# A change to a kernel

A Trainium2 kernel in raw Bass. Each change is traced through the code before it is run; then its result is given, and at the end why.

## The inputs

From the reference program:

~~~python
kernel_name = 'mk_perceiver_d2_seqx_r4_f1c90a'
~~~

The reference program's inputs, by name, type and shape:

~~~text
x: float32 [8, 64, 512]
ctx_1024: float32 [8, 1601, 256]
mask_BxS2_bf1: bool [8, 1601]
L0_xattn_Wq: float32 [512, 512]
L0_xattn_bq: float32 [512]
L0_xattn_Wk: float32 [256, 512]
L0_xattn_bk: float32 [512]
L0_xattn_Wv: float32 [256, 512]
L0_xattn_bv: float32 [512]
L0_xattn_Wkv_dca: float32 [256, 1024]
L0_xattn_bkv_dca: float32 [1024]
L0_xattn_qn_w: float32 [32]
L0_xattn_qn_b: float32 [32]
L0_xattn_kn_w: float32 [32]
L0_xattn_kn_b: float32 [32]
L0_xattn_kn_dca_w: float32 [32]
L0_xattn_kn_dca_b: float32 [32]
L0_xattn_Wo: float32 [512, 512]
L0_xattn_bo: float32 [512]
L0_attn_W_Q: float32 [16, 128, 512]
L0_attn_W_K: float32 [16, 128, 512]
L0_attn_W_V: float32 [16, 128, 512]
L0_attn_W_O: float32 [16, 512, 128]
L0_ffn_gate_w: float32 [8, 512]
L0_ffn_w_up: float32 [1408, 512]
L0_ffn_w_gate: float32 [1408, 512]
L0_ffn_w_down: float32 [512, 1408]
L0_ffn_up_A: float32 [8, 16, 512]
L0_ffn_up_B: float32 [8, 1408, 16]
L0_ffn_gate_A: float32 [8, 16, 512]
L0_ffn_gate_B: float32 [8, 1408, 16]
L0_ffn_down_A: float32 [8, 16, 1408]
L0_ffn_down_B: float32 [8, 512, 16]
L1_xattn_Wq: float32 [512, 2048]
L1_xattn_Wk: float32 [256, 1024]
L1_xattn_Wv: float32 [256, 1024]
L1_xattn_Wo: float32 [2048, 512]
L1_attn_w_qkv: float32 [2560, 512]
L1_attn_w_o: float32 [512, 2048]
L1_ffn_w_up: float32 [1024, 512]
L1_ffn_w_down: float32 [512, 1024]
~~~

## The kernel

This version passes the check below. Parts that the changes do not touch are left out, as marked.

~~~python
from contextlib import ExitStack
import numpy as np
import concourse.bass as bass
import concourse.mybir as mybir
F32 = mybir.dt.float32
F32R = mybir.dt.float32r
BF16 = mybir.dt.bfloat16
U8 = mybir.dt.uint8
U32 = mybir.dt.uint32
ALU = mybir.AluOpType
ACT = mybir.ActivationFunctionType
AX = mybir.AxisListType
P = 128
B, S, D = 8, 64, 512
T = B * S // P
# ... lines 16 to 19 left out
FULL = KEYS // P
BIG = 1.0e30
LN_EPS = 1e-5
def spread(ap, n):
    return ap.unsqueeze(2).broadcast_to([ap.shape[0], ap.shape[1], n])
class Stage:
# ... lines 26 to 39 left out
class Bank:
# ... lines 41 to 51 left out
class Schedule:
# ... lines 53 to 56 left out
    def add(self, name, bank):
# ... lines 58 to 61 left out
        bank, n = self.place[part, name]
# ... lines 63 to 71 left out
class Link:
    def __init__(self, st, name):
        self.sem, self.n = st.sem(name), 0
    def __call__(self, eng, ins):
        ins.then_inc(self.sem, 1)
        self.n += 1
        eng.wait_ge(self.sem, self.n)
class NormTranspose:
    def __init__(self, st, c, ps, banks=(0, 1), transposed=True):
# ... lines 81 to 90 left out
    def vector(self, v):
        c = self.c
        for t in range(T + 1):
            if t < T:
                v.bn_stats(self.stats[:, t, :], c.X[:, t, :]).then_inc(self.stats_done, 1)
# ... lines 96 to 98 left out
        for t in range(T):
            v.wait_ge(self.rstd_done, 2 * t + 2)
            v.tensor_scalar(c.xn[:, t, :], c.X[:, t, :], self.meanvar[:, t, 0:1], self.rstd[:, t:t + 1],
                            ALU.subtract, ALU.mult).then_inc(self.xn_done, 1)
    def gpsimd(self, g):
        for t in range(T):
            rstd = self.rstd[:, t:t + 1]
            g.wait_ge(self.meanvar_done, t + 1)
            g.tensor_scalar(rstd, self.meanvar[:, t, 1:2], LN_EPS, None, ALU.add).then_inc(self.rstd_done, 1)
# ... lines 108 to 126 left out
def load_x(nc, c, x):
    with Stage(nc, "load") as st:
        loaded = st.sem("loaded")
        with nc.Block() as block:
            @block.sync
            def _(sp):
                sp.dma_start(c.X[:, :, :], x.rearrange("b s d -> (b s) d").rearrange("(t p) d -> p t d", p=P)
# ... lines 134 to 139 left out
def store_x(nc, c, out):
    with Stage(nc, "store") as st:
        stored = st.sem("stored")
        with nc.Block() as block:
            @block.sync
            def _(sp):
                sp.dma_start(out.rearrange("b s d -> (b s) d").rearrange("(t p) d -> p t d", p=P), c.X[:, :, :]
                             ).then_inc(stored, 16)
                sp.wait_ge(stored, 16)
class SmallSoftmax:
    def __init__(self, st, scale, mask, groups=T, keys=P):
        self.scale, self.mask, self.groups, self.keys = scale, mask, groups, keys
        self.logits = [st.sb(f"logits{i}", [P, groups, keys]) for i in range(2)]
        self.probs = [st.sb(f"probs{i}", [P, groups, keys]) for i in range(2)]
        self.rowmax = st.sb("rowmax", [P, 2, groups])
        self.rowsum = st.sb("rowsum", [P, 2, groups])
        self.scores_ready = st.sem("scores_ready")
        self.masked = st.sem("masked")
        self.max_done = st.sem("max_done")
        self.shifted = st.sem("shifted")
        self.exp_done = st.sem("exp_done")
        self.sum_done = st.sem("sum_done")
        self.inverse_done = st.sem("inverse_done")
        self.probs_ready = st.sem("probs_ready")
        self.probs_flipped = st.sem("probs_flipped")
    def vector_before_exp(self, v, bank, par, n, released=None):
        L = self.logits[par]
        v.wait_ge(self.scores_ready, n + 1)
        v.tensor_tensor(L[:, :, :], bank.rearrange("p (t k) -> p t k", t=self.groups), self.mask, ALU.add
                        ).then_inc(self.masked, 1)
        v.wait_ge(self.masked, n + 3)
        if released is not None:
            v.sem_inc(released, 1)
        v.tensor_reduce(self.rowmax[:, par, :], L[:, :, :], AX.X, ALU.max).then_inc(self.max_done, 1)
        v.wait_ge(self.max_done, n + 1)
        v.tensor_tensor(L[:, :, :], L[:, :, :], spread(self.rowmax[:, par, :], self.keys), ALU.subtract
                        ).then_inc(self.shifted, 1)
    def scalar_exp(self, act, par, n):
        act.wait_ge(self.shifted, n + 1)
        act.wait_ge(self.probs_flipped, n + 1)
        act.activation(self.probs[par][:, :, :], self.logits[par][:, :, :], ACT.Exp, scale=self.scale
                       ).then_inc(self.exp_done, 1)
    def vector_after_exp(self, v, par, n):
        R = self.probs[par]
        v.wait_ge(self.exp_done, n + 1)
        v.tensor_reduce(self.rowsum[:, par, :], R[:, :, :], AX.X, ALU.add).then_inc(self.sum_done, 1)
        v.wait_ge(self.sum_done, n + 1)
        v.reciprocal(self.rowsum[:, par, :], self.rowsum[:, par, :]).then_inc(self.inverse_done, 1)
# ... lines 188 to 193 stand in the diff
MAIN0 = KEYS - DCA
TAIL0 = MAIN0 - FULL * P
KT = FULL + 1
QK_EPS = 1e-6
SCALE0 = HD0 ** -0.5
TILES = 2 * KT
def key_slot(par, n, life):
    place, runs = (TILES * par + n) % (2 * TILES), 2 * TILES // life
    longer = 2 * TILES % runs
    if place < longer * (life + 1):
        return place % (life + 1)
    return (place - longer * (life + 1)) % life
def lagged(part, n, lag):
    t = n - lag
    return None if t >= TILES or t < 0 and part == "first" else t
def half_at(part, n, step):
    for f in (-2, -1, 0, 1):
        if n == KT * f + step and not (f < 0 and part == "first"):
            return f
    return None
def cross_attention_0(nc, c, d):
    with Stage(nc, "x0") as st:
        ps = st.psum()
        qT = st.sb("qT", [P, HG0, B * S])
        wkv = [st.sb(f"wkv{i}", [P, CC, 2, 2, 8 * HD0], F32R) for i in range(2)]
# ... lines 219 to 235 left out
def x0_queries_and_side_keys(nc, c, d, ps, qT, wkv, bk, kn, ctxT, load_context):
    with Stage(nc, "x0a") as st:
# ... lines 238 to 250 left out
        mask = st.sb("mask", [P, 2 * DCA])
# ... lines 252 to 259 left out
        sm = SmallSoftmax(st, SCALE0, mask[:, :].unsqueeze(1).broadcast_to([P, 4 * T, 2 * DCA]), 4 * T, 2 * DCA)
# ... lines 261 to 286 left out
        with nc.Block() as block:
            @block.sync
            def _(sp):
# ... lines 290 to 301 left out
                for j in range(4):
                    rows = slice(32 * j, 32 * j + 32)
                    for tile, w, bias in ((qn, d["L0_xattn_qn_w"], d["L0_xattn_qn_b"]), (kn, d["L0_xattn_kn_w"], d["L0_xattn_kn_b"]),
                                          (sn, d["L0_xattn_kn_dca_w"], d["L0_xattn_kn_dca_b"])):
                        for i, a in enumerate((w, bias)):
                            sp.dma_start(tile[rows, i:i + 1], a.rearrange("(p a) -> p a", a=1)).then_inc(loaded_m, 16)
                sp.dma_start(mask[:, :], c.tables["side_mask"]).then_inc(loaded_mask, 16)
                load_context(sp, d["ctx_1024"][0])
            @block.gpsimd
            def _(g):
# ... lines 312 to 322 left out
                for i in range(T + 1):
                    g.wait_ge(sums, i + 1)
                    g.tensor_scalar(hrstd[:, i, :], hstat[:, i, :], 1.0 / HD0, QK_EPS, ALU.mult, ALU.add
# ... lines 326 to 335 left out
            def _(v):
                ln.vector(v)
                def center(i):
# ... lines 339 to 345 left out
                    v.tensor_tensor(flat, ps[:, QUERY_BANKS[i], :], bq[:, :] if i < T else bside[:, :], ALU.add
                                    ).then_inc(bank_read, 1)
                    v.wait_ge(bank_read, i + 1)
                    vec(v, v.tensor_reduce(hstat[:, i, :], hb[:, :, :], AX.X, ALU.add))
                    vec(v, v.tensor_scalar(hstat[:, i, :], hstat[:, i, :], 1.0 / HD0, None, ALU.mult))
                    v.tensor_tensor(hb[:, :, :], hb[:, :, :], spread(hstat[:, i, :], HD0), ALU.subtract
                                    ).then_inc(centered, 1)
                def squares_sum(i):
                    v.wait_ge(squared, i + 1)
                    v.tensor_reduce(hstat[:, i, :], squares[:, :, :], AX.X, ALU.add).then_inc(sums, 1)
                def scale(i):
                    v.wait_ge(rstd, 2 * i + 2)
                    v.tensor_tensor(heads[i % 2][:, :, :], heads[i % 2][:, :, :], spread(hrstd[:, i, :], HD0), ALU.mult
# ... lines 359 to 386 left out
                v.tensor_tensor(vbias[:, 2, :], vbias[:, 0, :], vbias[:, 1, :], ALU.add).then_inc(bias_done, 1)
# ... lines 388 to 393 left out
            def _(pe):
                pe.sem_inc(sm.probs_flipped, 2)
                pe.sem_inc(sm.masked, 2)
# ... lines 397 to 438 left out
                def scores(g):
                    pe.wait_ge(sm.masked, g + 1)
# ... lines 441 to 443 left out
                    mm.then_inc(sm.scores_ready, 1)
                def flip(g):
                    pe.wait_ge(sm.probs_ready, g + 1)
# ... lines 447 to 452 left out
                    mm.then_inc(sm.probs_flipped, 1)
# ... lines 454 to 473 left out
            def _(act):
                ln.scalar(act)
                for i in range(T + 2):
# ... lines 477 to 486 left out
                    if 1 <= i <= T:
                        j = i - 1
                        act.wait_ge(flipped, j + 1)
                        act.activation(qT[:, :, j * P:(j + 1) * P], ps[:, j % 2, :].rearrange("p (g n) -> p g n", g=HG0),
                                       ACT.Identity, scale=qn[:, 0:1], bias=qn[:, 1:2]).then_inc(scaled, 1)
                act.wait_ge(flipped, T + 1)
                act.wait_ge(zeroed, 2)
                for j in range(4):
                    rows = slice(32 * j, 32 * j + 32)
                    act.activation(kside[rows, :, :, 32 * j:32 * j + 32],
                                   ps[rows, T % 2, :].rearrange("p (g t n) -> p g t n", g=HG0, t=T), ACT.Identity,
                                   scale=sn[rows, 0:1], bias=sn[rows, 1:2]).then_inc(scaled, 1)
# ... lines 499 to 506 left out
                def tail(g):
                    act.wait_ge(sm.probs_flipped, g + 3)
# ... lines 509 to 522 left out
def x0_main_attention(nc, c, d, ps, qT, wkv, bk, kn, ctxT, y, load_context, y_loaded, load_output):
    with Stage(nc, "x0b") as st:
# ... lines 525 to 543 left out
        rowmax = st.sb("rowmax", [P, 2, 4])
# ... lines 545 to 547 left out
        total = [c.xT[:, 2 + f, :] for f in range(2)]
# ... lines 549 to 589 left out
        begun, scored, kept, max_done = st.sem("begun"), st.sem("scored"), st.sem("kept"), st.sem("max_done")
        shifted, exp_done, summed, pv_done = st.sem("shifted"), st.sem("exp_done"), st.sem("summed"), st.sem("pv_done")
# ... lines 592 to 607 left out
        with nc.Block() as block:
# ... lines 609 to 615 left out
            def _(pe):
# ... lines 617 to 687 left out
                def step(part, seq, n):
# ... lines 689 to 694 left out
                    if f is not None:
                        pe.wait_ge(rowmax_done, 3 * (2 * seq + f) + 3)
                        if not (part == "first" and f == 0):
                            pe.wait_ge(shifted, TILES * seq + KT * f)
# ... lines 699 to 735 left out
                    if f is not None:
                        bank, nth = place["maxima", 2 * seq + f]
                        pe.wait_ge(kv_free[bank], nth + 1)
                        pe.wait_ge(max_done, (KT - 1) * (2 * seq + f + 1))
# ... lines 740 to 746 left out
                    if t is not None:
                        half, kt = (t % TILES) // KT, t % KT
                        m = size(kt)
                        pe.wait_ge(exp_done, TILES * seq + (t + 1))
# ... lines 751 to 764 left out
            def _(g_):
                def deviations(seq, half, j):
# ... lines 767 to 771 left out
                    ins = g_.tensor_tensor(r, r, c.minus_half[:, 0:8].unsqueeze(1).broadcast_to([P, whole, 8]), ALU.pow)
                    if whole < n:
                        r = krstd[0:TAIL0, half, FULL, :]
                        ins = g_.tensor_tensor(r, r, c.minus_half[0:TAIL0, 0:8], ALU.pow)
                    ins.then_inc(rstd_done, 1)
                def step(part, seq, n):
                    t = lagged(part, n, LAG_SUB)
                    if t is not None and t % KT and not (part == "last" and t >= LATE):
# ... lines 780 to 787 left out
                        g_.wait_ge(exp_done, TILES * seq + (t + 1))
                        g_.sem_inc(apart, 1)
                        g_.tensor_tensor(total[half][0:m, :], old, src, ALU.add).then_inc(summed, 1)
# ... lines 791 to 793 left out
                steps(lambda e: deviations(0, e[1], e[2]) if e[0] == "T" else None, step)
            @block.vector
            def _(v):
# ... lines 797 to 810 left out
                v.tensor_scalar(headkn[:, :], headsum[:, :], kn[:, 1:2], None, ALU.mult).then_inc(ready, 1)
                for bank in KV_BANKS:
                    v.sem_inc(kv_free[bank], 1)
                def take(seq, e):
# ... lines 815 to 824 left out
                    if e[0] == "T":
# ... lines 826 to 829 left out
                        ins = v.tensor_scalar(krstd[:, half, t0:t0 + whole, :],
                                              ps[:, bank, 0:32 * whole].rearrange("p (t h) -> p t h", h=32)[:, :, 0:8],
                                              1.0 / HD0, QK_EPS, ALU.mult, ALU.add)
                        if whole < n:
                            ins = v.tensor_scalar(krstd[0:TAIL0, half, FULL, :], ps[0:TAIL0, bank, 32 * whole:32 * whole + 8],
                                                  1.0 / HD0, QK_EPS, ALU.mult, ALU.add)
                        ins.then_inc(w_done, 1)
                        v.wait_ge(w_done, 8 * seq + (4 * half + j + 1))
                        v.sem_inc(kv_free[bank], 1)
                def step(part, seq, n):
                    t = lagged(part, n, LAG_SUB)
                    if t is not None:
# ... lines 842 to 846 left out
                        v.tensor_tensor(slot, slot, ps[0:m, M_BANK, :], ALU.subtract).then_inc(shifted, 1)
                    t = lagged(part, n, LAG_SUB + 1)
                    if part == "last" and t is not None and t >= LATE:
                        m = size(t % KT)
                        v.wait_ge(exp_done, TILES * seq + (t + 1))
# ... lines 852 to 855 left out
                    if f is not None:
# ... lines 857 to 859 left out
                        v.tensor_reduce(inv, four(ps[:, bank, :]), AX.X, ALU.add).then_inc(rowsum_done, 1)
                        v.wait_ge(rowsum_done, 2 * (2 * seq + f) + 1)
                        v.sem_inc(kv_free[bank], 1)
                        v.reciprocal(inv, inv).then_inc(rowsum_done, 1)
                    if n < TILES:
# ... lines 865 to 874 left out
                        v.tensor_tensor(slot.rearrange("p (h s) -> p h s", s=S),
                                        ps[0:m, S_BANKS[(TILES * seq + n) % len(S_BANKS)], :].rearrange("p (h s) -> p h s", s=S),
                                        spread(krstd[0:m, half, kt, :], S), ALU.mult).then_inc(kept, 1)
                        if kt:
# ... lines 879 to 882 left out
                            else:
                                v.wait_ge(max_done, (KT - 1) * (2 * seq + half) + (kt - 1))
                            v.tensor_tensor(run[half][0:m, :], before, slot, ALU.max).then_inc(max_done, 1)
                    f = half_at(part, n, 13)
                    if f is not None:
                        top, q = rowmax[:, f % 2, :], qshift[:, 8 * seq + 4 * f:8 * seq + 4 * f + 4]
                        v.wait_ge(max_flipped, 2 * seq + f + 1)
                        bank = place["maxima", 2 * seq + f][0]
                        v.tensor_reduce(top, four(ps[:, bank, :]), AX.X, ALU.max).then_inc(rowmax_done, 1)
                        v.wait_ge(rowmax_done, 3 * (2 * seq + f) + 1)
                        v.sem_inc(kv_free[bank], 1)
                        v.tensor_tensor(top, top, q, ALU.add).then_inc(rowmax_done, 1)
                        v.wait_ge(rowmax_done, 3 * (2 * seq + f) + 2)
                        v.tensor_tensor(top, top, q, ALU.subtract).then_inc(rowmax_done, 1)
                    f = half_at(part, n, 31)
                    if f is not None:
# ... lines 899 to 901 left out
                        for j in range(4):
                            rows = slice(32 * j, 32 * j + 32)
                            part_of = ps[rows, bank, :].rearrange("p (g h n) -> p g h n", g=2, h=4)[:, :, j, :]
                            ins = v.tensor_tensor(osb[rows, :, :], osb[rows, :, :], part_of, ALU.mult)
                        ins.then_inc(normed, 1)
# ... lines 907 to 910 left out
                        v.tensor_tensor(o, osb[:, :, :], o, ALU.add).then_inc(added, 1)
# ... lines 912 to 915 left out
            def _(act):
                def take(seq, e):
# ... lines 918 to 925 left out
                    if e[0] == "K":
                        _, half, j, g = e
                        k0, n = keys_of(j)
                        bias = kbias[:, 2 * half + g:2 * half + g + 1]
                        act.wait_ge(kv_full[bank], nth + 1)
                        act.activation(kT[:, g, k0:k0 + n], src[:, 0:n], ACT.Identity, bias=bias).then_inc(k_done, 1)
                        act.wait_ge(w_made, 8 * seq + (4 * half + j + 1))
                        act.activation(sq[g][:, 0:n], src[:, 0:n], ACT.Square, bias=bias).then_inc(sq_done, 1)
# ... lines 934 to 956 left out
                for hp in range(2):
                    for bp in range(2):
                        src = ps[64 * bp:64 * bp + 64, M_BANK, 0:16 * T].rearrange("p (t k a) -> p t k a", t=T, a=2)
                        dst = qshift[64 * hp:64 * hp + 64, :].rearrange("p (t a k) -> p t a k", t=T, a=2)
                        ins = act.activation(dst[:, :, bp, :], src[:, :, :, hp], ACT.Copy)
                ins.then_inc(prepared, 1)
                act.wait_ge(prepared, 2)
                def place_queries(seq, half):
                    for j in range(4):
                        rows = slice(32 * j, 32 * j + 32)
                        act.activation(qbd[rows, 2 * half:2 * half + 2, S * j:S * j + S],
                                       qT[rows, 2 * half:2 * half + 2, seq * S:seq * S + S], ACT.Identity,
                                       scale=kn[rows, 0:1]).then_inc(q_placed, 1)
                act.wait_ge(ready, 1)
                place_queries(0, 0)
                def step(part, seq, n):
# ... lines 973 to 986 left out
                    if t is not None:
                        m = size(t % KT)
                        slot = ring[0:m, slot_of(seq, t), :]
                        act.wait_ge(shifted, TILES * seq + (t + 1))
                        act.activation(slot, slot, ACT.Exp, scale=SCALE0).then_inc(exp_done, 1)
# ... lines 992 to 994 left out
def x0_output(nc, c, d, ps, ctxT, wo, bo, wo_loaded):
    with Stage(nc, "x0c") as st:
        projected, biased = st.sem("projected"), st.sem("biased")
        with nc.Block() as block:
# ... lines 999 to 1007 left out
            def _(v):
                v.wait_ge(wo_loaded, 32)
                for t in range(T):
                    v.tensor_tensor(c.X[:, t, :], c.X[:, t, :], bo[:, :], ALU.add).then_inc(biased, 1)
# ... lines 1012 to 1015 left out
HA, HDA = 16, 128
def self_attention_0(nc, c, d):
    with Stage(nc, "a0") as st:
# ... lines 1019 to 1030 left out
        causal = st.sb("causal", [P, P])
        ln = NormTranspose(st, c, ps)
        sm = SmallSoftmax(st, HDA ** -0.5, causal[:, :].unsqueeze(1).broadcast_to([P, T, P]))
# ... lines 1034 to 1045 left out
        def window(h, text):
            return [(h + {"W": 1, "N": -1, "F": -1, "V": -1, "O": -2}.get(w[0], 0), w[0], int(w[1:] or 0))
                    for w in text.split()]
# ... lines 1049 to 1081 left out
        with nc.Block() as block:
            @block.sync
            def _(sp):
# ... lines 1085 to 1090 left out
                for u in range(2):
                    load_qkv(u, slice(u, u + 1))
                    load_out(u, slice(u, u + 1))
                    if u == 0:
                        sp.dma_start(causal[:, :], c.tables["causal"]).then_inc(mask_loaded, 16)
# ... lines 1096 to 1242 left out
E, R, HF = 8, 16, 1408
HT = HF // P
ALPHA = 2.0
# ... lines 1246 to 1255 left out
def ffn_routing(nc, c, d, ps, cb, mk, a0, ad, bdT):
    with Stage(nc, "fr") as st:
# ... lines 1258 to 1265 left out
        logits = st.sb("logits", [P, T, E])
        top = st.sb("top", [P, T, 8])
# ... lines 1268 to 1282 left out
        with nc.Block() as block:
# ... lines 1284 to 1339 left out
            def _(act):
# ... lines 1341 to 1351 left out
                act.activation(pairT[:, 0, :], pairT[:, 0, :], ACT.Exp).then_inc(exp_out, 1)
            @block.vector
            def _(v):
# ... lines 1355 to 1357 left out
                for t in range(T):
                    ins = v.max(top[:, t, :], logits[:, t, :])
                vec(v, ins)
                for t in range(T):
                    ins = v.max_index(where[:, t, :], top[:, t, :], logits[:, t, :])
                vec(v, ins)
                v.tensor_copy(pair[:, 0, :, :], top[:, :, 0:2]).then_inc(pairs_ready, 1)
# ... lines 1365 to 1370 left out
                v.tensor_tensor(gates, gates, spread(gmax[:, :], S), ALU.subtract).then_inc(exp_in, 1)
# ... lines 1372 to 1374 left out
                v.tensor_tensor(gates, gates, spread(gsum[:, :], S), ALU.mult).then_inc(gates_ready, 1)
                v.wait_ge(loaded, 80)
                for s in range(2):
                    v.wait_ge(spread_ready, s + 1)
                    ins = v.tensor_scalar(mk[s][:, :], ps[:, (2, 5)[s], :], expert[:, :], ALPHA, ALU.is_equal, ALU.mult)
                vec(v, ins)
                v.wait_ge(a_ready, 2)
                for k in range(2):
                    v.tensor_tensor(a0[k][:, :], ps[:, 3 + k, :], mk[0][:, :], ALU.mult)
                    ins = v.tensor_tensor(a1[k][:, :], ps[:, 3 + k, :], mk[1][:, :], ALU.mult)
# ... lines 1385 to 1390 left out
def ffn_hidden(nc, c, d, ps, cb, mk, a0, ad, bdT):
    with Stage(nc, "fh") as st:
# ... lines 1393 to 1425 left out
        U, G, LOW = ps[:, 2, :], ps[:, 3, :], (ps[:, 4, :], ps[:, 5, :])
        def window(off, text):
            return [(off + {"W": 1, "w": 1, "L": 1, "l": 1, "A": -1}.get(w[0], 0), w[0], int(w[1:] or 0))
                    for w in text.split()]
# ... lines 1430 to 1464 left out
        with nc.Block() as block:
# ... lines 1466 to 1546 left out
            def _(act):
# ... lines 1548 to 1551 left out
                for s, ins in enumerate((a0, ad)):
                    for k in range(2):
                        act.activation(low_in[s][k][0][:, :], ins[k][:, :], ACT.Copy).then_inc(x_hi, 1)
# ... lines 1555 to 1587 left out
            def _(v):
# ... lines 1589 to 1597 left out
                def body(part, i, first):
                    for off, op, k in plan(part):
# ... lines 1600 to 1614 left out
                        if op == "G":
                            v.wait_ge(silu_done, 2 * h + k + 3)
                            v.wait_ge(g_ready, 2 * h + k + 1)
                            v.tensor_tensor(prod[k], silu[k], G, ALU.mult).then_inc(prod_done, 1)
                            v.wait_ge(prod_done, 2 * h + k + 3)
                            v.tensor_tensor(ch[u][k], prod[k], cb[k][:, :], ALU.mult).then_inc(ch_done, 1)
# ... lines 1621 to 1629 left out
                for s in range(2):
                    ins = v.tensor_tensor(low[s][:, :], LOW[s], mk[s][:, :], ALU.mult)
                ins.then_inc(zeroed, 1)
                v.wait_ge(zeroed, 2)
                v.tensor_tensor(low[0][:, :], low[0][:, :], low[1][:, :], ALU.add).then_inc(low_done, 1)
# ... lines 1635 to 1661 left out
def x1_queries(nc, c, d, ps, qz, wkT, mask8, load_context, mask_loaded):
    with Stage(nc, "x1a") as st:
# ... lines 1664 to 1674 left out
        with nc.Block() as block:
            @block.sync
            def _(sp):
# ... lines 1678 to 1684 left out
                for b in range(B):
                    keys = d["mask_BxS2_bf1"][b:b + 1, :]
                    sp.dma_start(mask8[KT * b:KT * b + FULL, :], keys[:, 0:FULL * P].rearrange("a (t p) -> (a t) p", p=P)
                                 ).then_inc(mask_loaded, 16)
                    sp.dma_start(mask8[KT * b + FULL:KT * b + KT, 0:TAIL1], keys[:, FULL * P:KEYS]).then_inc(mask_loaded, 16)
# ... lines 1690 to 1744 left out
def x1_attention(nc, c, d, ps, qz, wkT, y, mask8, load_context, y_loaded, mask_loaded):
    with Stage(nc, "x1b") as st:
# ... lines 1747 to 1755 left out
        py = st.sb("py", [P, CC, COLS])
        maskT = st.sb("maskT", [P, KT * B])
        keymask = st.sb("keymask", [P, KT])
        rowmax = st.sb("rowmax", [P, 2, 4])
# ... lines 1760 to 1762 left out
        total = [c.xT[:, 2 + f, :] for f in range(2)]
# ... lines 1764 to 1789 left out
        scored, max_done, kept = st.sem("scored"), st.sem("max_done"), st.sem("kept")
        shifted, exp_done, summed = st.sem("shifted"), st.sem("exp_done"), st.sem("summed")
# ... lines 1792 to 1807 left out
        with nc.Block() as block:
# ... lines 1809 to 1817 left out
            def _(pe):
# ... lines 1819 to 1842 left out
                def step(part, seq, par, n):
                    f = half_at(part, n, 14)
                    if f is not None:
                        pe.wait_ge(rowmax_done, 2 * seq + f + 1)
                        if not (part == "first" and f == 0):
                            pe.wait_ge(shifted, TILES * seq + KT * f)
# ... lines 1849 to 1880 left out
                    if f is not None:
                        pe.wait_ge(max_done, (KT - 1) * (2 * seq + f + 1))
# ... lines 1883 to 1917 left out
            def _(g_):
                def step(part, seq, par, n):
                    t = lagged(part, n, LAG_SUB)
                    if t is not None and t % KT:
# ... lines 1922 to 1929 left out
                        g_.wait_ge(exp_done, TILES * seq + (t + 1))
                        g_.sem_inc(apart, 1)
                        g_.tensor_tensor(total[half][0:m, :], old, src, ALU.add).then_inc(summed, 1)
# ... lines 1933 to 1940 left out
            def _(v):
                v.wait_ge(mask_loaded, 2 * B * 16)
                v.tensor_scalar(mask_rows[0:KT * B, :], mask8[:, :], 1.0, BIG, ALU.subtract, ALU.mult).then_inc(mask_ready, 1)
# ... lines 1944 to 1951 left out
                def step(part, seq, par, n):
# ... lines 1953 to 1960 left out
                    if t is not None:
# ... lines 1962 to 1966 left out
                        v.tensor_tensor(slot, slot, ps[0:m, M_BANK, :], ALU.subtract).then_inc(shifted, 1)
                    f = half_at(part, n, 28)
                    if f is not None:
                        inv = inverse[:, f % 2, :]
                        v.wait_ge(sum_flipped, 2 * seq + f + 3)
                        v.tensor_reduce(inv, four(ps[:, X_BANK, :]), AX.X, ALU.add).then_inc(rowsum_done, 1)
                        v.wait_ge(rowsum_done, 3 * (2 * seq + f) + 1)
                        v.reciprocal(inv, inv).then_inc(rowsum_done, 1)
# ... lines 1975 to 1980 left out
                    if n < TILES and n % KT:
# ... lines 1982 to 1987 left out
                        else:
                            v.wait_ge(max_done, (KT - 1) * (2 * seq + half) + (kt - 1))
# ... lines 1990 to 1992 left out
                        v.scalar_tensor_tensor(run[half][0:m, :], ps[0:m, S_BANK + n % 2, :], keymask[0:m, kt:kt + 1],
                                               old, ALU.add, ALU.max).then_inc(max_done, 1)
                    f = half_at(part, n, 13)
                    if f is not None:
                        v.wait_ge(max_flipped, 2 * seq + f + 1)
                        v.tensor_reduce(rowmax[:, f % 2, :], four(ps[:, X_BANK, :]), AX.X, ALU.max).then_inc(rowmax_done, 1)
                    f = half_at(part, n, 30)
                    if f is not None:
                        v.wait_ge(sum_spread, 2 * seq + f + 1)
                        v.wait_ge(out_full, 2 * seq + f + 1)
                        for ch in range(CC):
                            v.wait_ge(out_kept, 2 * (2 * seq + f) + (ch + 1))
                            v.tensor_tensor(py[:, ch, :], out_sb[:, ch, :], ps[:, X_BANK, :], ALU.mult).then_inc(normed, 1)
                steps(v, step)
            @block.scalar
            def _(act):
# ... lines 2009 to 2019 left out
                def step(part, seq, par, n):
                    f = half_at(part, n, 30)
                    if f is not None:
# ... lines 2023 to 2031 left out
                    if t is not None:
# ... lines 2033 to 2036 left out
                        act.wait_ge(exp_done, TILES * seq + (t + 1))
                        act.activation(p2[0][0:m, (t + TILES * par) % 4, :], ring[0:m, key_slot(par, t, LIFE), :], ACT.Copy
                                       ).then_inc(p_hi, 1)
                    t = lagged(part, n, LAG_SUB)
                    if t is not None:
                        m = size(t % KT)
                        slot = ring[0:m, key_slot(par, t, LIFE), :]
                        act.wait_ge(shifted, TILES * seq + (t + 1))
                        act.activation(slot, slot, ACT.Exp, scale=SCALE1).then_inc(exp_done, 1)
                    if n < TILES:
# ... lines 2047 to 2051 left out
                        if old is not None:
                            act.wait_ge(p_done, TILES * seq + (old + 1))
                            act.wait_ge(summed, (KT - 1) * (2 * seq + old // KT) + max(old % KT, 1))
                        if kt:
                            act.wait_ge(max_done, (KT - 1) * (2 * seq + n // KT) + kt)
                        else:
                            act.wait_ge(scored, TILES * seq + (n + 1))
                        act.activation(ring[0:m, key_slot(par, n, LIFE), :], ps[0:m, S_BANK + n % 2, :], ACT.Identity,
                                       bias=keymask[0:m, kt:kt + 1]).then_inc(kept, 1)
                    if n == TILES - 1 and part != "last":
                        act.wait_ge(max_done, (KT - 1) * (2 * seq + 2))
# ... lines 2063 to 2074 left out
                    if f is not None:
# ... lines 2076 to 2080 left out
def x1_output(nc, c, d, ps, zT):
    with Stage(nc, "x1c") as st:
        G = 2
        split_pair = lambda name, shape: [st.sb(f"{name}{i}", shape, F32R) for i in ("hi", "lo")]
        wo = [st.sb(f"wo{i}", [P, G, D]) for i in range(H1 // G)]
        w2 = [split_pair(f"w{u}", [P, G, D]) for u in range(2)]
        z2 = [split_pair(f"z{u}", [P, G, B * S]) for u in range(2)]
        loaded, projected = [st.sem(f"loaded{i}") for i in range(H1 // G)], st.sem("projected")
        w_hi, z_hi, w_done, z_done = st.sem("w_hi"), st.sem("z_hi"), st.sem("w_done"), st.sem("z_done")
        used = st.sem("used")
        with nc.Block() as block:
            @block.sync
            def _(sp):
                for i in range(H1 // G):
                    sp.dma_start(wo[i][:, :, :], d["L1_xattn_Wo"][i * G * P:(i + 1) * G * P, :]
                                 .rearrange("(h p) n -> p h n", p=P)).then_inc(loaded[i], 16)
            @block.tensor
            def _(pe):
                for i in range(H1 // G):
                    pe.wait_ge(w_done, i + 1)
                    pe.wait_ge(z_done, i + 1)
                    for t in range(T):
                        for j in range(G):
                            h = G * i + j
                            mm = matmul3(pe, ps[:, t, :], [a[:, j, t * P:(t + 1) * P] for a in z2[i % 2]],
                                         [a[:, j, :] for a in w2[i % 2]], start=(h == 0), stop=(h == H1 - 1))
                        if i == H1 // G - 1:
                            mm.then_inc(projected, 1)
                    if i < H1 // G - 1:
                        mm.then_inc(used, 1)
            @block.scalar
            def _(act):
                for i in range(H1 // G):
                    if i >= 2:
                        act.wait_ge(used, i - 1)
                    act.activation(z2[i % 2][0][:, :, :], zT[:, G * i:G * i + G, :], ACT.Copy).then_inc(z_hi, 1)
# ... lines 2117 to 2119 left out
            def _(v):
                for i in range(H1 // G):
                    v.wait_ge(z_hi, i + 1)
                    split(v, z2[i % 2][0][:, :, :], z2[i % 2][1][:, :, :], zT[:, G * i:G * i + G, :]).then_inc(z_done, 1)
                    v.wait_ge(w_hi, i + 1)
                    split(v, w2[i % 2][0][:, :, :], w2[i % 2][1][:, :, :], wo[i][:, :, :]).then_inc(w_done, 1)
                for t in range(T):
                    v.wait_ge(projected, t + 1)
                    v.tensor_tensor(c.X[:, t, :], c.X[:, t, :], ps[:, t, :], ALU.add)
HR, KVR, HDR = 32, 4, 64
PAIRSR = HR // KVR // 2
def self_attention_1(nc, c, d, load_after, gpsimd_after, scalar_after):
    with Stage(nc, "a1") as st:
        ps = st.psum()
        split_pair = lambda name, shape: [st.sb(f"{name}{i}", shape, F32R) for i in ("hi", "lo")]
        wn = [st.sb(f"wn{u}", [P, D]) for u in range(2)]
        won = [st.sb(f"won{u}", [P, DC, P]) for u in range(2)]
        wkvn = [st.sb(f"wkvn{k}", [HDR, D]) for k in range(2)]
        wT = [split_pair(f"wT{u}", [P, DC * P]) for u in range(2)]
        woT = [split_pair(f"woT{u}", [P, D]) for u in range(2)]
        wkT = split_pair("wkT", [P, DC, 2, HDR])
        wvT = st.sb("wvT", [P, DC, HDR])
        xT = split_pair("xT", [P, DC, B * S])
        zT = [split_pair(f"zT{u}", [P, B * S]) for u in range(2)]
        zeros = st.sb("zeros", [P, P], F32R)
        plain = [st.sb(f"plain{i}", [P, B * S]) for i in range(3)]
        straight = st.sb("straight", [P, B * S])
        crossed = st.sb("crossed", [P, B * S])
        cosine, sine = st.sb("cosine", [P, B * S]), st.sb("sine", [P, B * S])
        turn = st.sb("turn", [P, P])
        qT = [st.sb(f"qT{i}", [P, B * S]) for i in range(2)]
        kT = st.sb("kT", [P, B * S])
        vn = st.sb("vn", [P, T * HDR])
# ... lines 2153 to 2159 stand in the diff
        x_hi, x_done = st.sem("x_hi"), st.sem("x_done")
        wT_hi, wT_done = st.sem("wT_hi"), st.sem("wT_done")
        wo_hi, wo_done = st.sem("wo_hi"), st.sem("wo_done")
        kv_hi, kv_done = st.sem("kv_hi"), st.sem("kv_done")
        z_hi, z_done = st.sem("z_hi"), st.sem("z_done")
        v_done = st.sem("v_done")
        plain_done = st.sem("plain_done")
        straight_done = st.sem("straight_done")
        rotated = st.sem("rotated")
        apart = st.sem("apart")
        projected = st.sem("projected")
        full = [st.sem(f"full{i}") for i in range(4)]
        free = [st.sem(f"free{i}") for i in range(4)]
# ... lines 2173 to 2191 stand in the diff
        for part in ("prologue", "body", "last"):
            sched.begin(part)
            fill = 0
            for entry in plan(part):
                for name in fills(*entry):
                    sched.add(name, fill % 4)
                    fill += 1
                if part == "body" and entry[1:] in (("B", 0), ("C", 0), ("A", 1)):
                    fill += 1
        def wait_free(pe, part, i, name):
            bank, n = sched.find(part, i, name)
            pe.wait_ge(free[bank], n + 1)
            return ps[:, bank, :], full[bank]
        def wait_full(eng, part, i, name):
            bank, n = sched.find(part, i, name)
            eng.wait_ge(full[bank], n + 1)
            return ps[:, bank, :], free[bank]
        def wait_copied(eng, part, i, name):
            bank, n = sched.find(part, i, name)
            eng.wait_ge(free[bank], n + 2)
        def head_no(part, i, off):
            return (i if part != "prologue" else -1) + (off + 2) // PAIRSR
        def rotation_no(part, i, off, k):
            return (1 + PAIRSR) * head_no(part, i, off) + (0 if k else 1 + (off + 2) % PAIRSR)
        def steps(eng, body):
# ... lines 2217 to 2220 left out
        with nc.Block() as block:
            @block.sync
            def _(sp):
# ... lines 2224 to 2229 left out
                def load_kv(g):
                    for k in range(2):
                        sp.dma_start(wkvn[k][:, :], w[bass.ds(g * HDR + (HR + KVR * k) * HDR, HDR), :]
# ... lines 2233 to 2242 left out
                for dst, src in ((turn, c.tables["turn"]), (cosine, c.tables["cosine"]), (sine, c.tables["sine"]),
                                 (causal, c.tables["causal"])):
# ... lines 2245 to 2258 left out
            def _(g_):
                ln.gpsimd(g_)
                g_.wait_ge(tables_loaded, 64)
                def body(part, i, first):
                    for off, op, k in plan(part):
                        if op != "R":
# ... lines 2265 to 2270 left out
                        g_.tensor_tensor(straight[:, :], src[:, :], cosine[:, :], ALU.mult).then_inc(straight_done, 1)
# ... lines 2272 to 2274 left out
            def _(pe):
                pe.sem_inc(sm.probs_flipped, 2)
                pe.sem_inc(sm.masked, 2)
# ... lines 2278 to 2285 left out
                def body(part, i, first):
                    for off, op, k in plan(part):
# ... lines 2288 to 2292 left out
                        if op == "W":
# ... lines 2294 to 2298 left out
                        if op == "G":
# ... lines 2300 to 2304 left out
                        if op == "A":
# ... lines 2306 to 2308 left out
                            for j in range(DC):
                                mm = pe.transpose(out[:, j * HDR:(j + 1) * HDR], wkvn[k][:, j * P:(j + 1) * P],
                                                  c.ident[0:HDR, 0:HDR])
# ... lines 2312 to 2323 left out
                        if op == "C":
                            pe.wait_ge(kv_done, 2 * g + 2)
                            pe.sem_inc(apart, 1)
                            for t in range(T):
                                for j in range(DC):
                                    mm = pe.matmul(out[:, t * HDR:(t + 1) * HDR], c.xT[:, j, t * P:(t + 1) * P],
                                                   wvT[:, j, :], start=(j == 0), stop=(j == DC - 1))
                            mm.then_inc(done, 1)
                        if op == "R":
                            pe.wait_ge(plain_done, rotation_no(part, i, off, k) + 1)
                            pe.matmul(out, turn[:, :], plain[2 if k else u][:, :], start=True, stop=True).then_inc(done, 1)
                        if op == "S":
# ... lines 2336 to 2338 left out
                            for t in range(T):
                                for half in range(2):
                                    rows = slice(HDR * half, HDR * half + HDR)
                                    mm = pe.matmul(outs[half][0][:, t * P:(t + 1) * P], qT[u][rows, t * P:(t + 1) * P],
                                                   kT[rows, t * P:(t + 1) * P], start=True, stop=True)
                                    if t == T - 1:
                                        mm.then_inc(sm.scores_ready, 1)
                        if op == "F":
                            pe.wait_ge(sm.probs_ready, 2 * m + k + 1)
                            pe.sem_inc(apart, 1)
                            for t in range(T):
                                mm = pe.transpose(out[:, t * P:(t + 1) * P], sm.probs[k][:, t, :], c.ident[:, :])
                            mm.then_inc(done, 1)
                        if op == "V":
# ... lines 2353 to 2373 left out
            def _(act):
# ... lines 2375 to 2379 left out
                def body(part, i, first):
                    for off, op, k in plan(part):
# ... lines 2382 to 2404 left out
                        if op == "C":
                            act.activation(vn[:, :], src[:, 0:T * HDR], ACT.Copy).then_inc(done, 1)
                            wait_copied(act, part, i, (off, op, k))
                            act.sem_inc(v_done, 1)
                        if op == "F":
                            act.sem_inc(sm.probs_flipped, 1)
# ... lines 2411 to 2416 left out
            def _(v):
# ... lines 2418 to 2426 left out
                def body(part, i, first):
                    for off, op, k in plan(part):
# ... lines 2429 to 2446 left out
                        if op == "R":
# ... lines 2448 to 2450 left out
                            v.tensor_tensor(crossed[:, :], src, sine[:, :], ALU.mult).then_inc(done, 1)
# ... lines 2452 to 2470 left out
def self_attention_1_and_ffn(nc, c, d):
    with Stage(nc, "fw") as st:
# ... lines 2473 to 2493 left out
        def sum_weights(act):
            for k in range(2):
# ... lines 2496 to 2498 left out
                act.activation(scrap[:, :], wn[k][:, :], ACT.Abs, accum_out=wsum[:, k:k + 1]).then_inc(sums_done, 1)
        self_attention_1(nc, c, d, load, make_signs, sum_weights)
        ternary_ffn(nc, c, d, wn, signed, wsum, loaded, signs_done, sums_done, scrap)
def ternary_ffn(nc, c, d, wn, signed, wsum, loaded, signs_done, sums_done, low):
    with Stage(nc, "tf") as st:
# ... lines 2504 to 2527 left out
        W, Y = ps[:, 2:4, :], ps[:, 6:8, :]
# ... lines 2529 to 2533 left out
        with nc.Block() as block:
# ... lines 2535 to 2620 left out
            def _(act):
# ... lines 2622 to 2642 left out
                def hidden(n):
# ... lines 2644 to 2647 left out
                    for o in range(2):
# ... lines 2649 to 2652 left out
                        act.activation(part, Y[:, o, :], ACT.Relu, scale=stat[:, t, 0, 2:3]).then_inc(up_read, 1)
# ... lines 2654 to 2672 left out
            def _(v):
# ... lines 2674 to 2678 left out
                def transform(n):
# ... lines 2680 to 2696 left out
                    v.tensor_scalar(x, raw, s[:, 1:2], ROUND, ALU.mult, ALU.add).then_inc(walsh_read, 1)
# ... lines 2698 to 2730 left out
def constants():
# ... lines 2732 to 2734 left out
    causal = np.where(same & (q[None, :] <= q[:, None]), 0.0, -BIG).astype(np.float32)
# ... lines 2736 to 2752 left out
        self.X = sb("X", [P, T, D])
# ... lines 2754 to 2788 left out
~~~

## The check

Each version is built for the chip and then run in the instruction-level simulator with its race detector on. The run must end, and the outputs must be finite and agree with the reference within bounds. A version can fail by a data race, a semaphore race, a deadlock, NaN or inf, wrong values, a read of memory that it has not written, or a refusal by the build. The simulator fills memory that was never written with NaN and refuses most reads of bytes that still belong to an earlier tile.

## Change 1, to the kernel above

~~~diff
--- before.py
+++ after.py
@@ -188,6 +188,32 @@
         v.wait_ge(self.inverse_done, n + 1)
         v.tensor_tensor(R[:, :, :], R[:, :, :], spread(self.rowsum[:, par, :], self.keys), ALU.mult
                         ).then_inc(self.probs_ready, 1)
+class TileSoftmax(SmallSoftmax):
+    def vector_before_exp(self, v, bank, par, n, released=None):
+        L, top = self.logits[par], self.rowmax[:, par, :]
+        v.wait_ge(self.scores_ready, n + 1)
+        v.tensor_tensor(L[:, :, :], bank.rearrange("p (t k) -> p t k", t=self.groups), self.mask, ALU.add
+                        ).then_inc(self.masked, 1)
+        v.wait_ge(self.masked, n + 3)
+        if released is not None:
+            v.sem_inc(released, 1)
+        v.tensor_reduce(top, L[:, :, :], AX.X, ALU.max).then_inc(self.max_done, 1)
+        v.wait_ge(self.max_done, n + 1)
+        v.tensor_scalar(top, top, -self.scale, None, ALU.mult).then_inc(self.shifted, 1)
+    def scalar_exp(self, act, par, n):
+        act.wait_ge(self.shifted, n + 1)
+        act.wait_ge(self.probs_flipped, n + 1)
+        for t in range(self.groups):
+            ins = act.activation(self.probs[par][:, t, :], self.logits[par][:, t, :], ACT.Exp,
+                                 bias=self.rowmax[:, par, t:t + 1], scale=self.scale,
+                                 accum_out=self.rowsum[:, par, t:t + 1])
+        ins.then_inc(self.exp_done, 1)
+    def vector_after_exp(self, v, par, n):
+        R, total = self.probs[par], self.rowsum[:, par, :]
+        v.wait_ge(self.exp_done, n + 1)
+        v.reciprocal(total, total).then_inc(self.inverse_done, 1)
+        v.wait_ge(self.inverse_done, n + 1)
+        v.tensor_tensor(R[:, :, :], R[:, :, :], spread(total, self.keys), ALU.mult).then_inc(self.probs_ready, 1)
 H0, HD0 = 16, 32
 HG0 = H0 // 4
 DCA = 16
@@ -2153,7 +2179,7 @@
         pT = [st.sb(f"pT{u}", [P, T * P]) for u in range(2)]
         causal = st.sb("causal", [P, P])
         ln = NormTranspose(st, c, ps)
-        sm = SmallSoftmax(st, HDR ** -0.5, causal[:, :].unsqueeze(1).broadcast_to([P, T, P]))
+        sm = TileSoftmax(st, HDR ** -0.5, causal[:, :].unsqueeze(1).broadcast_to([P, T, P]))
         wn_loaded = [st.sem(f"wn_loaded{u}") for u in range(2)]
         won_loaded = [st.sem(f"won_loaded{u}") for u in range(2)]
         kv_loaded, tables_loaded, zeroed = st.sem("kv_loaded"), st.sem("tables_loaded"), st.sem("zeroed")
@@ -2173,19 +2199,19 @@
         def window(off, text):
             return [(off + {"W": 1, "Q": 1, "A": 1, "N": -1, "F": -1, "V": -1, "O": -2}.get(w[0], 0), w[0], int(w[1:] or 0))
                     for w in text.split()]
-        HEAD = "N R1 R0 W O F0 F1 G S V C Q"
-        INNER = "N R0 W O F0 F1 G S V Q"
-        TAIL = "N R0 W A0 O F0 F1 G A1 S"
+        HEAD = "N W G R1 R0 O F0 F1 S V C Q"
+        INNER = "N W G R0 O F0 F1 S V Q"
+        TAIL = "N W G R0 A0 O F0 F1 A1 S"
         PAIRS = KVR * PAIRSR
         STEPS = KVR - 1
         def plan(part):
             if part == "prologue":
-                return (window(1, "A0 A1 W") + window(2, "B") + window(1, "Q") + window(2, "R1 R0 W G S C Q")
-                        + window(3, "N R0 W G F0 F1 S V Q"))
+                return (window(1, "A0 A1 W") + window(2, "B") + window(1, "Q") + window(2, "W G R1 R0 S C Q")
+                        + window(3, "N W G R0 F0 F1 S V Q"))
             if part == "body":
                 return (window(0, INNER) + window(1, TAIL) + window(2, "B") + window(1, "V Q") + window(2, HEAD)
                         + window(3, INNER))
-            return (window(0, INNER) + window(1, "N R0 O F0 F1 G S V") + window(2, "N O F0 F1 V")
+            return (window(0, INNER) + window(1, "N G R0 O F0 F1 S V") + window(2, "N O F0 F1 V")
                     + window(3, "O"))
         fills = lambda off, op, k: [] if op in "NO" else [(off, op, 0), (off, op, 1)] if op == "S" else [(off, op, k)]
         sched = Schedule(STEPS)
~~~

### Trace

1. Hunks, in order.
   - Hunk 1 adds `TileSoftmax`. `sum_done` is no longer counted.
   - Hunk 2 makes `sm` in `self_attention_1` a `TileSoftmax`, with T = 4 groups and 128 keys.
   - Hunk 3 reorders `HEAD`, `INNER`, `TAIL`, the prologue and the last part. `W` and `G` move ahead of `R`, and `G` moves ahead of `O`, `F0` and `F1`. This touches PSUM banks 0 to 3 through `fill % 4`, plus `wT`, `woT`, `qT` and `kT`.

2. Arithmetic of hunk 1. The old code gave exp(scale * (L - max)). The new one stores `top = -scale * max` and runs Exp with `scale=self.scale` and `bias=rowmax[:, par, t:t + 1]`, which is the same value. Masked entries near -1e30 times 0.125 give exp = 0, and the row maximum, which gives exp(0) = 1, keeps each row sum at 1 or more. No inf arises.

3. Operands. The bias is a [128,1] fp32 slice of SBUF, and the Trainium skill's ScalarE page allows a per-partition pointer as bias. `accum_out` is also a [128,1] fp32 slice, and that page says ACTIVATE can give an accumulator output. The same call form stands in `sum_weights`: `accum_out=wsum[:, k:k + 1]`. Each t has its own column. The operands are legal.

4. Does `rowmax` reach ScalarE complete? The reduce counts `max_done`, VectorE waits `n + 1`, then the in-place multiply counts `shifted`. ACT waits `shifted >= n + 1`. For n = 0 that is 1, for n = 1 it is 2. The read is ordered.

5. Could the reduce of n + 2 overwrite `rowmax[:, par]` while Exp n reads it? The plan has `N` at offset -1, placed before `F` (offset -1), and `F` waits `probs_ready`. This fits `N` being `vector_after_exp`, and `N` precedes `S` of the same window. VectorE would then wait `exp_done >= n + 1` before the reduce of n + 2. Independently, `logits[par]` has the same reader and is overwritten earlier in the same call, so the protection needed there also covers `rowmax`.

6. Could ACT write `rowsum[:, par]` for n while VectorE still multiplies with that of n - 2? ACT waits `probs_flipped >= n + 1`, and PE pre-adds 2. For n = 2 the value 3 needs one real flip, that of n = 0. The flip's transposes waited `probs_ready >= 1`, which is the multiply itself. Closed.

7. `exp_done` is counted only on the fourth activation. ScalarE's queue is strict FIFO, and all four are on it. A wait on the last is the form used at `ins.then_inc(prepared, 1)` after a loop of activations. With `sum_done` gone its only visible wait is gone too, and `reciprocal` is gated by `exp_done`. The softmax half holds up.

8. Banks in hunk 3. Number of fills per window: `INNER` old and new holds the same letters, and so do `HEAD` and `TAIL`. The extra `fill += 1` after B, C and `A1` also occurs equally often. `Schedule` recomputes banks and counts from `plan`, and all engines that use these banks walk the same plan. For a body window 0, W, G, R0 take three consecutive banks, each last used four fills back. No count breaks.

9. Rotation data. `R0` of head off reads `plain[u]`, filled by `Q` of the window before, and `R` still precedes `S` and `Q`. `W` at offset +1 writes `wT[(off+1)%2]`, last read by `Q` of off - 1, two windows back. Both hold.

10. `G` and `O`. There are two buffers: `woT = [split_pair(f"woT{u}", [P, D]) for u in range(2)]`. `G` has offset 0, `O` has offset -2. In body window 2, `G` is for pair 2 and `O` for pair 0, so both use u = 0 if u is the parity of the pair, as the two-element lists suggest. Is `woT[0]` still needed when `G` refills it?

11. Old order, `INNER = "N R0 W O F0 F1 G S V Q"`: PE issued `O` of pair 0, then the transposes of `G` of pair 2. The Trainium skill's TensorE page states that MATMULs start and complete in program order. The copy out of G's bank waits `full[bank]`, which therefore also proved that `O` had finished reading `woT[0]`. That order alone made two buffers enough.

12. New order, `"N W G R0 O F0 F1 S V Q"`: PE runs `G` of pair 2, signals `full`, then runs `R0`, then `O` of pair 0. The copy engine, released by `full[bank]`, writes `woT[0]` while `O` of pair 0 has yet to read it. Three generations (pairs 0, 1, 2) are alive over two buffers. `O` can wait for `wo_done` of pair 0, but that count was reached long before.

13. Could another wait hold the copy back? The stage's semaphores are all printed: the loads, `x_`, `wT_`, `wo_`, `kv_`, `z_` pairs, `v_done`, `plain_done`, `straight_done`, `rotated`, `apart`, `projected`, `full`, `free`, plus those of `ln` and `sm`. None is named for `woT` being used up. Only `projected` could count each `O`; in `x1_output` that name marks finished tiles only, while a separate `used` guards refills. The bodies of `G` and `O` are left out, so a per-pair wait on `projected` cannot be excluded. The diff adds no wait.

14. If such a wait existed, would it deadlock? PE would go through `R0`, whose `plain_done` comes from an earlier window, and reach `O` without needing G's copy. It would not obviously hang. So the alternatives are a pass with a hidden guard, or an unordered write and read of `woT[u]`.

15. Ranking. The softmax change closes on `exp_done`, `shifted` and `probs_flipped`. The reorder takes away the only visible ordering between `O` of pair off - 2 and the refill of the same `woT` buffer by `G` of pair off. The first meeting is in the body's first window, since the prologue has no `O`. The detector should report an unordered SBUF access there before any value is compared. The forecast is a data race, with the hidden lines as the remaining doubt.

Verdict before the run: it fails with a data race (chance of passing: 30 in 100).

### Result

The version failed with a data race.

~~~text
RaceCondition: Single-core race (core 0)
WRITE(a1_woT0hi) without proper synchronization with prior op READ(a1_woT0hi) which is PE instruction #10870, but this WRITE is only synchronized with PE instructions through #10857.
Prior Instruction I-23582 :  PE Matmult out=[dt.float32@a1_ps_set+3584:[[4096, 128], [1, 512]]] in=[dt.float32r@a1_woT0hi_set:[[512, 128], [1, 512]], dt.float32r@a1_zT0lo_set+384:[[512, 128], [1, 128]]] start_tensor_calc=False stop_tensor_calc=False tile_size=(128, 128) tile_position=(0, 0) 
Current Instruction I-24378 : ACT Activation wait:S[a1_full1]>=R[Activation_tmp_24375] out=[dt.float32r@a1_woT0hi_set:[[512, 128], [1, 512]]] in=[dt.float32@a1_ps_set+512:[[4096, 128], [1, 512]], 0, 1, 0] func=ActivationFunctionType.Copy  update:S[a1_wo_hi]++1
  F
~~~

## Trying a fix

Step 12 found it: the ACT copy into a1_woT0hi, released by a1_full1, is ordered only through PE #10857, while Matmult #10870 still reads that buffer. Every printed window containing both letters needs `O` before `G`, so the bank's `full` again covers the old reader.

~~~diff
--- before.py
+++ after.py
@@ -2200,7 +2200,7 @@
             return [(off + {"W": 1, "Q": 1, "A": 1, "N": -1, "F": -1, "V": -1, "O": -2}.get(w[0], 0), w[0], int(w[1:] or 0))
                     for w in text.split()]
-        HEAD = "N W G R1 R0 O F0 F1 S V C Q"
-        INNER = "N W G R0 O F0 F1 S V Q"
-        TAIL = "N W G R0 A0 O F0 F1 A1 S"
+        HEAD = "N W R1 R0 O G F0 F1 S V C Q"
+        INNER = "N W R0 O G F0 F1 S V Q"
+        TAIL = "N W R0 A0 O G F0 F1 A1 S"
         PAIRS = KVR * PAIRSR
         STEPS = KVR - 1
@@ -2212,5 +2212,5 @@
                 return (window(0, INNER) + window(1, TAIL) + window(2, "B") + window(1, "V Q") + window(2, HEAD)
                         + window(3, INNER))
-            return (window(0, INNER) + window(1, "N G R0 O F0 F1 S V") + window(2, "N O F0 F1 V")
+            return (window(0, INNER) + window(1, "N R0 O G F0 F1 S V") + window(2, "N O F0 F1 V")
                     + window(3, "O"))
         fills = lambda off, op, k: [] if op in "NO" else [(off, op, 0), (off, op, 1)] if op == "S" else [(off, op, k)]
~~~

PE now issues every `O` before the `G` that refills its buffer, so `full` covers those reads. `W` stays ahead of `R` and `G` ahead of `F0`. The prologue has no `O` and stays. Fill counts per part are unchanged and `Schedule` recomputes the banks. The remaining risk is a left-out wait that leans on the old order, or a fault in the new softmax hidden behind this one; both look small. Chance of passing: 85 in 100.

The patched version passed the check.

The pass confirms that `O` before `G` closes the reported race, with `TileSoftmax` kept; the patched version was not run on a chip. The patch cures the fault by restoring queue order. It gives up `G` ahead of `R` and `O`, but keeps `W` ahead of `R` and `G` ahead of `F0`. The prologue has no `O` and needs no mending. No run tested the `last` line alone, so its need is not proven.

## Why change 1 failed

The deciding rule is the Trainium skill's: engines run in parallel and only semaphores order them. Before the change `G` stood after `O` in PE's queue. MATMULs start and complete in program order, so the `full` signal of G's bank also proved that `O` had finished reading the buffer. A chip's result could be wrong too: the copy can overwrite weights that `O` has yet to read (not run on a chip).

The trace in hindsight. Step 12 decided it, and the run of the patched version bears it out. Some details are false. Step 8's "each last used four fills back" fails on the first pass: `fill` restarts at 0 for each part and the prologue has 22 fills, so `W` and `G` there take banks used two fills back; the recomputed counts still hold. Step 13 says that the stage's semaphores "are all printed: the loads, ...", but its list omits `zeroed`, printed beside `tables_loaded`; the conclusion is unaffected. Its open doubt is settled: no hidden wait, on `projected` or otherwise, held this copy behind `O`. Steps 10 and 13 leaned on unprinted bodies of `G` and `O`, and step 5 guessed what `N` does. Step 15's place, the body's first window, fits pair 0 and pair 2 as `head_no` counts them (`off + 2`; step 10 counted by window offset and so wrote window 2). It also fits `full1`, since `G` is the second fill there while in window 2 it takes bank 0, but the message does not name the window. The patched version keeps `TileSoftmax`, so steps 2 to 7 stand as far as the simulator shows.

To carry over. When a schedule string of a software pipeline is reordered, check for each double-buffered tile whether the refill is still ordered after the last read of the old contents, either because the full signal that it waits for is attached to a compute instruction that follows that read on the consumer engine's queue or through another wait; recomputed bank counts protect the PSUM banks but not the SBUF tile behind them.
